# A change to a kernel

A Trainium2 kernel in Tile for eight cores. Each change is traced through the code before it is run; then its result is given, and at the end why.

## The inputs

From the reference program:

~~~python
kernel_name = 'mk_vit_tower_d1_tok_img1024_r4_e381e9'
~~~

The reference program's inputs, by name, type and shape, before any split over the cores:

~~~text
x: bfloat16 [64, 3, 96, 96]
L0_tok_W: bfloat16 [256, 768]
L0_tok_b: bfloat16 [256]
L0_tok_cls_token: bfloat16 [1, 1, 256]
L0_tok_pos_embedding: bfloat16 [1, 37, 256]
L0_attn_Wq: bfloat16 [256, 1024]
L0_attn_bq: bfloat16 [1024]
L0_attn_Wk: bfloat16 [256, 1024]
L0_attn_bk: bfloat16 [1024]
L0_attn_Wv: bfloat16 [256, 1024]
L0_attn_bv: bfloat16 [1024]
L0_attn_Wo: bfloat16 [1024, 256]
L0_attn_bo: bfloat16 [256]
L0_ffn_q_node_w: bfloat16 [15, 256]
L0_ffn_q_node_b: bfloat16 [15]
L0_ffn_q_w1: bfloat16 [16, 256, 64]
L0_ffn_q_b1: bfloat16 [16, 64]
L0_ffn_q_w2: bfloat16 [16, 64, 256]
L0_ffn_q_b2: bfloat16 [16, 256]
L0_ffn_k_node_w: bfloat16 [15, 256]
L0_ffn_k_node_b: bfloat16 [15]
L0_ffn_k_w1: bfloat16 [16, 256, 64]
L0_ffn_k_b1: bfloat16 [16, 64]
L0_ffn_k_w2: bfloat16 [16, 64, 256]
L0_ffn_k_b2: bfloat16 [16, 256]
L0_ffn_v_node_w: bfloat16 [15, 256]
L0_ffn_v_node_b: bfloat16 [15]
L0_ffn_v_w1: bfloat16 [16, 256, 64]
L0_ffn_v_b1: bfloat16 [16, 64]
L0_ffn_v_w2: bfloat16 [16, 64, 256]
L0_ffn_v_b2: bfloat16 [16, 256]
~~~

## The kernel

This version passes the check below. Lines that stand in the diff are not repeated here, as marked.

~~~python
import concourse.bass as bass
import concourse.tile as tile
from concourse import mybir
from concourse.masks import make_identity
# ... lines 5 to 23 stand in the diff
    Fi = {f: {n: ins[f"{p[2]}{f}_{n}"] for n in ("node_w", "node_b", "w1", "b1", "w2", "b2")} for f in FFN}
    with tc.sbuf_pool(name="const", bufs=1) as cp, tc.sbuf_pool(name="work", bufs=2) as wp, \
# ... lines 26 to 264 stand in the diff
            for lv in (1, 2):
                n = 2 ** lv
                cur = wp.tile([128, 6, n, 2], BF, name=f"t{lv + 1}")
                vec.tensor_tensor(cur[:, :, :, 1], prev[:], b[:, :, n - 1:2 * n - 1], OP.mult)
                vec.tensor_tensor(cur[:, :, :, 0], prev[:], cur[:, :, :, 1], OP.subtract)
                prev = cur[:].rearrange("p g n t -> p g (n t)")
            sr = wp.tile([128, 6, 8, 2, 8], BF, name="sr")
# ... lines 272 to 330 stand in the diff
            vec.tensor_tensor(sh[:], ps[:], mx[:].unsqueeze(2).to_broadcast([128, 2, 37]), OP.subtract)
# ... lines 332 to 369 stand in the diff
~~~

## The check

Each version is built for the chip and then run in the instruction-level simulator with its race detector on. The run must end, and the outputs must be finite and agree with the reference within bounds. A version can fail by a data race, a semaphore race, a deadlock, NaN or inf, wrong values, a read of memory that it has not written, or a refusal by the build. The simulator fills memory that was never written with NaN and refuses most reads of bytes that still belong to an earlier tile. Tile gives a tile its slot at its first write; tiles of one tag take their slots in the order in which the code first writes them, while other ready work may be reordered; a deadlock over slots is found when the kernel is built.

## Change 1, to the kernel above

~~~diff
--- before.py
+++ after.py
@@ -5,19 +5,21 @@
 from concourse.kernels.custom_comms.mesh import tile_mesh_allgather_device
 BF = mybir.dt.bfloat16
 F32 = mybir.dt.float32
+I32 = mybir.dt.int32
 AF = mybir.ActivationFunctionType
 OP = mybir.AluOpType
 AX = mybir.AxisListType
 CORES = ("core_a", "core_b", "hbm")
 FFN = ("q", "k", "v")
 EPS = 1e-5
+MAGIC, K1, K2 = float(0x5F1FFFF9), 2.38924456, 0.703952253
 def input_shard_spec():
     return {"x": (CORES, None, None, None)}
 def kernel(tc, ins, outs):
     nc = tc.nc
     out = outs[0][:]
     ins = {k: v[:] for k, v in ins.items()}
-    vec, act, pe, pool = nc.vector, nc.scalar, nc.tensor, nc.gpsimd
+    vec, act, pe, pool, sp = nc.vector, nc.scalar, nc.tensor, nc.gpsimd, nc.sync
     p = "L0_tok_", "L0_attn_", "L0_ffn_"
     W, Wb, cls, pos = (ins[p[0] + n] for n in ("W", "b", "cls_token", "pos_embedding"))
     A = {n: ins[p[1] + n] for n in ("Wq", "bq", "Wk", "bk", "Wv", "bv", "Wo", "bo")}
@@ -26,239 +28,251 @@
             tc.psum_pool(name="ps", bufs=8) as pp:
         def psum(shape, dt, name):
             return pp.tile(shape, dt, name=name, tag="ps")
+        xs = [cp.tile([72, 1536], BF, name=f"xs{h}") for h in range(2)]
+        xrows = ins["x"].rearrange("b c (hp ph) w -> (b c hp) (ph w)", ph=16)
+        Ws = cp.tile([128, 2, 768], BF, name="Ws")
+        rows = cp.tile([22, 128], BF, name="rows")
+        poss = cp.tile([37, 256], BF, name="poss")
+        sp.dma_start(out=xs[0][:], in_=xrows[0:72, :])
+        act.dma_start(out=xs[1][:], in_=xrows[72:144, :])
+        sp.dma_start(out=Ws[:], in_=W.rearrange("(t p) k -> p t k", p=128))
+        def rowload(q, a, b, src):
+            q.dma_start(out=rows[a:b, :], in_=src.rearrange("(t p) -> t p", p=128))
+        act.dma_start(out=poss[:], in_=pos[0])
+        rowload(act, 0, 2, Wb)
+        rowload(act, 2, 4, cls[0, 0])
+        rowload(sp, 4, 12, A["bq"])
+        rowload(sp, 12, 20, A["bk"])
+        rowload(sp, 20, 22, A["bo"])
         dummy = cp.tile([128, 1], F32, name="dummy")
         vec.memset(dummy[:], 1.0)
         dummy2 = cp.tile([128, 1], F32, name="dummy2")
-        act.activation(dummy2[:], dummy[:], AF.Ln)
-        epst = cp.tile([128, 1], F32, name="epst")
-        vec.memset(epst[:], EPS)
+        act.activation(dummy2[:], dummy[:], AF.Exp)
         ident = cp.tile([128, 128], BF, name="ident")
         make_identity(nc, ident[:])
         ident32 = cp.tile([128, 128], F32, name="ident32")
-        make_identity(nc, ident32[:])
-        ones = cp.tile([128, 128], F32, name="ones")
+        vec.tensor_copy(ident32[:], ident[:])
+        ones = cp.tile([128, 32], F32, name="ones")
         vec.memset(ones[:], 1.0 / 256.0)
-        xs = []
-        for h in range(2):
-            t = cp.tile([72, 1536], BF, name=f"xs{h}")
-            xs.append(t)
-        xrows = ins["x"].rearrange("b c (hp ph) w -> (b c hp) (ph w)", ph=16)
-        Ws = cp.tile([128, 2, 768], BF, name="Ws")
-        nc.sync.dma_start(out=xs[0][:], in_=xrows[0:72, :])
-        nc.sync.dma_start(out=Ws[:], in_=W.rearrange("(t p) k -> p t k", p=128))
-        nc.sync.dma_start(out=xs[1][:], in_=xrows[72:144, :])
-        poss = cp.tile([37, 256], BF, name="poss")
-        pool.dma_start(out=poss[:], in_=pos[0])
-        rows = cp.tile([32, 128], BF, name="rows")
-        vec.memset(rows[:], 0.0)
-        pool.dma_start(out=rows[0:2, :], in_=Wb.rearrange("(t p) -> t p", p=128))
-        pool.dma_start(out=rows[2:4, :], in_=cls[0, 0].rearrange("(t p) -> t p", p=128))
-        pool.dma_start(out=rows[4:12, :], in_=A["bq"].rearrange("(t p) -> t p", p=128))
-        pool.dma_start(out=rows[12:20, :], in_=A["bk"].rearrange("(t p) -> t p", p=128))
-        pool.dma_start(out=rows[20:22, :], in_=A["bo"].rearrange("(t p) -> t p", p=128))
-        Wt = {}
-        for n in ("Wq", "Wk", "Wv"):
-            Wt[n] = cp.tile([128, 2, 1024], BF, name=n)
-            nc.sync.dma_start(out=Wt[n][:], in_=A[n].rearrange("(c p) n -> p c n", p=128))
+        bc = cp.tile([128, 128], F32, name="bc")
+        vec.memset(bc[:], 0.5 * K2 / 32.0)
+        H = range(2)
+        xhi = [cp.tile([128, 2, 8, 64], BF, name=f"xhi{l}") for l in range(2)]
+        xlo = [cp.tile([128, 2, 8, 64], BF, name=f"xlo{l}") for l in range(2)]
+        k32 = cp.tile([128, 8, 323], F32, name="k32")
+        h2 = cp.tile([128, 2, 8, 64], F32, name="h2")
+        hidv = [cp.tile([128, 8, 4, 64], BF, name=f"hidv{h}") for h in H]
+        q2 = [cp.tile([128, 2, 175], BF, name=f"q2_{h}") for h in H]
+        P = [cp.tile([128, 2, 128], BF, name=f"P{h}") for h in H]
+        for t in xhi[:1] + xlo[:1]:
+            for c in range(2):
+                vec.memset(t[:, c, :, 37:64], 0.0)
+        vec.memset(k32[:, :, 296:323], 0.0)
+        Wt = {n: cp.tile([128, 2, 1024], BF, name=n) for n in ("Wq", "Wk", "Wv")}
+        for n in ("Wq", "Wk"):
+            sp.dma_start(out=Wt[n][:], in_=A[n].rearrange("(c p) n -> p c n", p=128))
         bvb = cp.tile([128, 1024], BF, name="bvb")
         pool.dma_start(out=bvb[:], in_=A["bv"].partition_broadcast(128))
-        Wo = cp.tile([128, 8, 256], BF, name="Wo")
-        nc.sync.dma_start(out=Wo[:], in_=A["Wo"].rearrange("(t p) n -> p t n", p=128))
+        sp.dma_start(out=Wt["Wv"][:], in_=A["Wv"].rearrange("(c p) n -> p c n", p=128))
         nws = cp.tile([45, 256], BF, name="nws")
         nbb = cp.tile([128, 45], BF, name="nbb")
         b1s = cp.tile([128, 3, 8], BF, name="b1s")
         b2x = cp.tile([128, 3, 256], BF, name="b2x")
-        pool.memset(b2x[:], 0.0)
         for i, f in enumerate(FFN):
             pool.dma_start(out=nws[15 * i:15 * i + 15, :], in_=Fi[f]["node_w"])
             pool.dma_start(out=nbb[:, 15 * i:15 * i + 15], in_=Fi[f]["node_b"].partition_broadcast(128))
+        pool.memset(b2x[:], 0.0)
+        for t in xhi[1:] + xlo[1:]:
+            for c in range(2):
+                pool.memset(t[:, c, :, 37:64], 0.0)
+        for c in range(2):
+            pool.memset(h2[:, c, :, 37:64], 0.0)
+        for i, f in enumerate(FFN):
             pool.dma_start(out=b1s[:, i, :], in_=Fi[f]["b1"].rearrange("l h -> (l h)").rearrange("(p j) -> p j", j=8))
             pool.dma_start(out=b2x[0:128:8, i, :], in_=Fi[f]["b2"])
+        for h in H:
+            pool.memset(q2[h][:, :, 148:175], 0.0)
+            pool.memset(P[h][:], 0.0)
+            for j in range(8):
+                pool.memset(hidv[h][:, j, :, 37:64], 0.0)
+        Wo = cp.tile([128, 8, 256], BF, name="Wo")
+        sp.dma_start(out=Wo[:], in_=A["Wo"].rearrange("(t p) n -> p t n", p=128))
         w1, w2 = {}, {}
         for f in FFN:
             w1[f] = cp.tile([128, 2, 1024], BF, name=f"w1{f}")
             for c in range(2):
-                nc.sync.dma_start(out=w1[f][:, c, :].rearrange("p (l h) -> p l h", l=16),
-                                  in_=Fi[f]["w1"][:, c * 128:(c + 1) * 128, :].rearrange("l p h -> p l h"))
+                sp.dma_start(out=w1[f][:, c, :].rearrange("p (l h) -> p l h", l=16),
+                             in_=Fi[f]["w1"][:, c * 128:(c + 1) * 128, :].rearrange("l p h -> p l h"))
             w2[f] = cp.tile([128, 8, 256], BF, name=f"w2{f}")
-            nc.sync.dma_start(out=w2[f][:], in_=Fi[f]["w2"].rearrange("l h o -> (l h) o").rearrange("(p j) o -> p j o", j=8))
-        rps = psum([128, 32], BF, "rps")
-        pe.transpose(rps[:], rows[:], ident[0:32, 0:32])
-        rT = cp.tile([128, 32], F32, name="rT")
-        vec.tensor_copy(rT[:], rps[:])
-        bkq = cp.tile([128, 8], F32, name="bkq")
-        vec.tensor_scalar(bkq[:], rT[:, 12:20], 0.125, None, OP.mult)
-        pps = psum([128, 2, 38], BF, "pps")
-        for t in range(2):
-            pe.transpose(pps[:, t, 0:37], poss[:, t * 128:(t + 1) * 128], ident[0:37, 0:37])
+            sp.dma_start(out=w2[f][:], in_=Fi[f]["w2"].rearrange("l h o -> (l h) o").rearrange("(p j) o -> p j o", j=8))
+        xT = cp.tile([128, 2, 144, 6], BF, name="xT")
+        WT = cp.tile([128, 2, 6, 128], BF, name="WT")
+        rT = cp.tile([128, 22], F32, name="rT")
         posb = cp.tile([128, 2, 37], F32, name="posb")
-        for t in range(2):
-            vec.tensor_scalar(posb[:, t, 1:37], pps[:, t, 1:37], rT[:, t:t + 1], None, OP.add)
-            vec.tensor_scalar(posb[:, t, 0:1], pps[:, t, 0:1], rT[:, 2 + t:3 + t], None, OP.add)
-        WT = cp.tile([128, 2, 6, 128], BF, name="WT")
-        for t in range(2):
-            wps = psum([128, 6, 128], BF, "wps")
-            for k in range(6):
-                pe.transpose(wps[:, k, :], Ws[:, t, k * 128:(k + 1) * 128], ident[:])
-            (vec.tensor_copy if t == 0 else act.copy)(WT[:, t], wps[:])
-        nps = psum([128, 2, 46], BF, "nps")
-        for c in range(2):
-            pe.transpose(nps[:, c, 0:45], nws[:, c * 128:(c + 1) * 128], ident[0:45, 0:45])
-        nwT = cp.tile([128, 2, 45], BF, name="nwT")
-        vec.tensor_copy(nwT[:], nps[:, :, 0:45])
-        nnb = cp.tile([128, 45], F32, name="nnb")
-        vec.tensor_scalar(nnb[:], nbb[:], -1.0, None, OP.mult)
-        b1c = cp.tile([128, 3, 8], F32, name="b1c")
-        vec.tensor_copy(b1c[:], b1s[:])
-        H = range(2)
-        k32 = [cp.tile([128, 8, 4, 64], F32, name=f"k32_{h}") for h in H]
-        xhi = [[cp.tile([128, 2, 4, 64], BF, name=f"xhi{l}_{h}") for h in H] for l in range(2)]
-        xlo = [[cp.tile([128, 2, 4, 64], BF, name=f"xlo{l}_{h}") for h in H] for l in range(2)]
-        h2 = [cp.tile([128, 2, 4, 64], F32, name=f"h2_{h}") for h in H]
-        hidv = [cp.tile([128, 8, 4, 64], BF, name=f"hidv{h}") for h in H]
-        M = [cp.tile([128, 3, 4, 64], BF, name=f"M{h}") for h in H]
-        q2 = [cp.tile([128, 2, 4, 64], BF, name=f"q2_{h}") for h in H]
-        P = [cp.tile([128, 2, 128], BF, name=f"P{h}") for h in H]
-        for h in H:
-            for l in range(2):
-                pool.memset(xhi[l][h][:], 0.0)
-                pool.memset(xlo[l][h][:], 0.0)
-            pool.memset(k32[h][:], 0.0)
-            pool.memset(h2[h][:], 0.0)
-            pool.memset(hidv[h][:], 0.0)
-            pool.memset(M[h][:], 0.0)
-            pool.memset(q2[h][:], 0.0)
-            pool.memset(P[h][:], 0.0)
-        def embed(h):
+        hh = cp.tile([128, 2, 8, 37], F32, name="hh")
+        def xtrans(h):
             pt = psum([128, 2, 6, 72], BF, "pt")
             xv = xs[h][:].rearrange("p (ph w) -> p ph w", w=96)
-            xp = wp.tile([72, 2, 6, 8, 16], BF, name="xp", bufs=1)
+            xp = wp.tile([72, 2, 6, 8, 16], BF, name="xp")
             for hf in range(2):
-                vec.tensor_copy(xp[:, hf], xv[:, hf * 8:(hf + 1) * 8, :].rearrange("p a (w b) -> p w a b", w=6))
+                (vec.tensor_copy, act.copy)[hf](xp[:, hf], xv[:, hf * 8:(hf + 1) * 8, :].rearrange("p a (w b) -> p w a b", w=6))
+            for hf in range(2):
                 for w in range(6):
                     pe.transpose(pt[:, hf, w, :], xp[:, hf, w].rearrange("p a b -> p (a b)"), ident[0:72, 0:72])
-            xT = wp.tile([128, 2, 72, 6], BF, name="xT")
-            vec.tensor_copy(xT[:, 0].rearrange("p x w -> p w x"), pt[:, 0])
-            act.copy(xT[:, 1].rearrange("p x w -> p w x"), pt[:, 1])
-            hh = wp.tile([128, 2, 4, 37], F32, name="hh")
-            xr = xT[:].rearrange("p f (b c q) w -> p f b c (q w)", b=4, c=3)
-            for t in range(2):
-                ps = psum([128, 4, 36], F32, "eps")
+            for hf in range(2):
+                (vec.tensor_copy, act.copy)[hf](xT[:, hf, 72 * h:72 * h + 72].rearrange("p x w -> p w x"), pt[:, hf])
+        def wtrans():
+            for t in range(2):
+                wps = psum([128, 6, 128], BF, "wps")
+                for k in range(6):
+                    pe.transpose(wps[:, k, :], Ws[:, t, k * 128:(k + 1) * 128], ident[:])
+                (act.copy, vec.tensor_copy)[t](WT[:, t], wps[:])
+        def smalls():
+            rps = psum([128, 22], BF, "rps")
+            pe.transpose(rps[:], rows[:], ident[0:22, 0:22])
+            vec.tensor_copy(rT[:], rps[:])
+            pps = psum([128, 2, 38], BF, "pps")
+            for t in range(2):
+                pe.transpose(pps[:, t, 0:37], poss[:, t * 128:(t + 1) * 128], ident[0:37, 0:37])
+            for t in range(2):
+                vec.tensor_scalar(posb[:, t, 1:37], pps[:, t, 1:37], rT[:, t:t + 1], None, OP.add)
+                vec.tensor_scalar(posb[:, t, 0:1], pps[:, t, 0:1], rT[:, 2 + t:3 + t], None, OP.add)
+                vec.tensor_copy(hh[:, t, :, 0:1], posb[:, t, 0:1].unsqueeze(1).to_broadcast([128, 8, 1]))
+        def embed():
+            xr = xT[:].rearrange("p f (b c q) w -> p f b c (q w)", b=8, c=3)
+            for t in range(2):
+                ps = psum([128, 8, 36], F32, "eps")
                 n = 0
                 for c in range(3):
                     for hf in range(2):
                         pe.matmul(ps[:], lhsT=WT[:, t, c * 2 + hf, :], rhs=xr[:, hf, :, c, :], start=n == 0, stop=n == 5)
                         n += 1
-                vec.tensor_tensor(hh[:, t, :, 1:37], ps[:], posb[:, t, 1:37].unsqueeze(1).to_broadcast([128, 4, 36]), OP.add)
-                vec.tensor_copy(hh[:, t, :, 0:1], posb[:, t, 0:1].unsqueeze(1).to_broadcast([128, 4, 1]))
-            return hh
-        def lnorm(src, l, h):
-            mps = psum([128, 4, 37], F32, "mps")
-            for t in range(2):
-                pe.matmul(mps[:], lhsT=ones[:], rhs=src(t), start=t == 0, stop=t == 1)
-            hc = wp.tile([128, 2, 4, 37], F32, name="hc")
-            sq = wp.tile([128, 2, 4, 37], F32, name="sq")
-            for t in range(2):
-                vec.tensor_tensor(hc[:, t], src(t), mps[:], OP.subtract)
-                act.activation(sq[:, t], hc[:, t], AF.Square)
-            vps = psum([128, 4, 37], F32, "vps")
-            for t in range(2):
-                pe.matmul(vps[:], lhsT=ones[:], rhs=sq[:, t], start=t == 0, stop=t == 1)
-            ly = wp.tile([128, 4, 37], F32, name="ly")
-            act.activation(ly[:], vps[:], AF.Ln, bias=epst[:])
-            y0 = wp.tile([128, 4, 37], F32, name="y0")
-            act.activation(y0[:], ly[:], AF.Exp, scale=-0.5)
-            yy = wp.tile([128, 4, 37], F32, name="yy")
-            act.activation(yy[:], y0[:], AF.Square)
-            z = wp.tile([128, 4, 37], F32, name="z")
-            vec.scalar_tensor_tensor(z[:], vps[:], EPS, yy[:], OP.add, OP.mult)
-            vec.tensor_scalar(z[:], z[:], -0.5, 1.5, OP.mult, OP.add)
-            y1 = wp.tile([128, 4, 37], F32, name="y1")
-            vec.tensor_tensor(y1[:], z[:], y0[:], OP.mult)
-            xh32 = wp.tile([128, 2, 4, 37], F32, name="xh32")
-            for t in range(2):
-                vec.tensor_tensor(xh32[:, t], hc[:, t], y1[:], OP.mult)
-                act.copy(xhi[l][h][:, t, :, 0:37], xh32[:, t])
-                vec.tensor_tensor(xlo[l][h][:, t, :, 0:37], xh32[:, t], xhi[l][h][:, t, :, 0:37], OP.subtract)
-        def qk(h):
-            q32 = wp.tile([128, 8, 4, 37], F32, name="q32")
+                vec.tensor_tensor(hh[:, t, :, 1:37], ps[:], posb[:, t, 1:37].unsqueeze(1).to_broadcast([128, 8, 36]), OP.add)
+        def ln_stats(src, g, l):
+            n = 37 * g
+            sq = wp.tile([128, 2, 4 * g, 37], F32, name=f"sq{g}", bufs=1)
+            for t in range(2):
+                act.activation(sq[:, t], src(t, 0, 4 * g), AF.Square)
+            st = psum([128, 2, g, 37], F32, "st")
+            for s in range(2):
+                for t in range(2):
+                    for k in range(4):
+                        rhs = sq[:, t, k * g:(k + 1) * g] if s else src(t, k * g, (k + 1) * g)
+                        pe.matmul(st[32 * k:32 * k + 32, s], lhsT=ones[:], rhs=rhs, start=t == 0, stop=t == 1, tile_position=(0, 32 * k))
+            st = st[:].rearrange("p s g n -> p s (g n)")
+            def tile_(name, k=1):
+                return wp.tile([128, k, n] if k > 1 else [128, n], F32, name=f"{name}{g}")
+            m2, v, y, t1, R = tile_("m2"), tile_("v"), tile_("y"), tile_("t1"), tile_("R", 2)
+            m = tile_("m")
+            vec.tensor_copy(m[:], st[:, 0])
+            vec.tensor_tensor(m2[:], m[:], m[:], OP.mult)
+            vec.scalar_tensor_tensor(v[:], st[:, 1], EPS, m2[:], OP.add, OP.subtract)
+            vec.tensor_scalar(y[:].bitcast(I32), v[:].bitcast(I32), -0.5, MAGIC, OP.mult, OP.add)
+            vec.tensor_tensor(t1[:], y[:], y[:], OP.mult)
+            vec.tensor_tensor(t1[:], t1[:], v[:], OP.mult)
+            vec.scalar_tensor_tensor(y[:], t1[:], K1, y[:], OP.subtract, OP.mult)
+            vec.scalar_tensor_tensor(t1[:], y[:], K2 * K2, y[:], OP.mult, OP.mult)
+            vec.tensor_tensor(t1[:], t1[:], v[:], OP.mult)
+            vec.scalar_tensor_tensor(R[:, 0], t1[:], 3.0, y[:], OP.subtract, OP.mult)
+            vec.scalar_tensor_tensor(R[:, 1], m[:], -1.0, R[:, 0], OP.mult, OP.mult)
+            return R
+        def ln_apply(src, R, g, l, i0):
+            bps = [psum([128, 4 * g, 37], F32, f"bps{s}") for s in range(2)]
+            for s in range(2):
+                for k in range(4):
+                    r = slice(32 * k, 32 * k + 32)
+                    pe.matmul(bps[s][:, k * g:(k + 1) * g], lhsT=bc[r, :], rhs=R[r, s], start=True, stop=True, tile_position=(32 * k, 0))
+            xa = wp.tile([128, 2, 4 * g, 37], F32, name=f"xa{g}", bufs=1)
+            for t in range(2):
+                vec.tensor_tensor(xa[:, t], src(t, 0, 4 * g), bps[0][:], OP.mult)
+                vec.tensor_tensor(xa[:, t], xa[:, t], bps[1][:], OP.add)
+                d = slice(i0, i0 + 4 * g)
+                act.copy(xhi[l][:, t, d, 0:37], xa[:, t])
+                vec.tensor_tensor(xlo[l][:, t, d, 0:37], xa[:, t], xhi[l][:, t, d, 0:37], OP.subtract)
+        q32 = cp.tile([128, 8, 8, 37], F32, name="q32")
+        def qk():
             for t in range(8):
                 for nm in ("Wq", "Wk"):
-                    ps = psum([128, 4, 37], F32, "qps")
+                    ps = psum([128, 8, 37], F32, "qps")
                     n = 0
                     for c in range(2):
                         for xx in (xhi, xlo):
-                            pe.matmul(ps[:], lhsT=Wt[nm][:, c, t * 128:(t + 1) * 128], rhs=xx[0][h][:, c, :, 0:37], start=n == 0, stop=n == 3)
+                            pe.matmul(ps[:], lhsT=Wt[nm][:, c, t * 128:(t + 1) * 128], rhs=xx[0][:, c, :, 0:37], start=n == 0, stop=n == 3)
                             n += 1
                     if nm == "Wq":
                         act.activation(q32[:, t], ps[:], AF.Identity, bias=rT[:, 4 + t:5 + t])
                     else:
-                        vec.tensor_scalar(k32[h][:, t, :, 0:37], ps[:], 0.125, bkq[:, t:t + 1], OP.mult, OP.add)
-            return q32
-        def vproj(h):
+                        vec.tensor_scalar(k32[:, t, 0:296], ps[:].rearrange("p i n -> p (i n)"), rT[:, 12 + t:13 + t], None, OP.add)
+        v32 = [cp.tile([128, 1024], F32, name=f"v32_{pr}") for pr in range(4)]
+        def vproj(pr):
+            for g in range(2):
+                ps = psum([128, 512], F32, "vps2")
+                n = 0
+                for c in range(2):
+                    for xx in (xhi, xlo):
+                        lt = xx[0][:, c, 2 * pr:2 * pr + 2, :].rearrange("p i n -> p (i n)")
+                        pe.matmul(ps[:], lhsT=lt, rhs=Wt["Wv"][:, c, g * 512:(g + 1) * 512], start=n == 0, stop=n == 3)
+                        n += 1
+                vec.tensor_tensor(v32[pr][:, g * 512:(g + 1) * 512], ps[:], bvb[:, g * 512:(g + 1) * 512], OP.add)
+        def scores(pr):
+            ps = [psum([128, 8, 37], F32, f"sps{e}") for e in range(2)]
+            for t in range(8):
+                for i in range(2):
+                    a = (2 * pr + i) * 37
+                    for e in range(2):
+                        r = slice(64 * e, 64 * e + 64)
+                        pe.matmul(ps[e][64 * i:64 * i + 64, t, :], lhsT=k32[r, t, a:a + 64], rhs=q32[r, t, 2 * pr + i, :], start=True, stop=True)
             res = []
-            for pr in range(2):
-                v32 = wp.tile([128, 1024], F32, name=f"v32_{pr}")
-                for g in range(2):
-                    ps = psum([128, 512], F32, "vps2")
-                    n = 0
-                    for c in range(2):
-                        for xx in (xhi, xlo):
-                            lt = xx[0][h][:, c, 2 * pr:2 * pr + 2, :].rearrange("p i n -> p (i n)")
-                            pe.matmul(ps[:], lhsT=lt, rhs=Wt["Wv"][:, c, g * 512:(g + 1) * 512], start=n == 0, stop=n == 3)
-                            n += 1
-                    vec.tensor_tensor(v32[:, g * 512:(g + 1) * 512], ps[:], bvb[:, g * 512:(g + 1) * 512], OP.add)
-                res.append(v32)
+            for e in range(2):
+                s = wp.tile([128, 8, 37], F32, name=f"s32_{e}")
+                act.activation(s[:], ps[e][:], AF.Copy, scale=0.125)
+                res.append(s)
             return res
-        def scores(h, q32):
-            s32 = {}
-            for pr in range(2):
-                ps = [psum([128, 8, 37], F32, f"sps{e}") for e in range(2)]
-                for t in range(8):
-                    for i in range(2):
-                        for e in range(2):
-                            r = slice(64 * e, 64 * e + 64)
-                            pe.matmul(ps[e][64 * i:64 * i + 64, t, :], lhsT=k32[h][r, t, 2 * pr + i, :], rhs=q32[r, t, 2 * pr + i, :], start=True, stop=True)
-                for e in range(2):
-                    s = wp.tile([128, 8, 37], F32, name=f"s32_{pr}{e}")
-                    act.copy(s[:], ps[e][:])
-                    s32[pr, e] = s
-            return s32
-        def attnv(h, s32, v32):
-            ohi = wp.tile([128, 8, 4, 37], BF, name="ohi")
-            olo = wp.tile([128, 8, 4, 37], BF, name="olo")
-            for pr in range(2):
-                ps = [psum([128, 8, 37], F32, f"ops{i}") for i in range(2)]
-                for t in range(8):
-                    for i in range(2):
-                        for e in range(2):
-                            r = slice(64 * i, 64 * i + 37)
-                            c0 = (2 * t + e) * 64
-                            pe.matmul(ps[i][64 * e:64 * e + 64, t, :], lhsT=v32[pr][r, c0:c0 + 64], rhs=s32[pr, e][r, t, :], start=True, stop=True)
+        ohi = [cp.tile([128, 8, 4, 37], BF, name=f"ohi{h}") for h in H]
+        olo = [cp.tile([128, 8, 4, 37], BF, name=f"olo{h}") for h in H]
+        def attnv(pr, s32):
+            ps = [psum([128, 8, 37], F32, f"ops{i}") for i in range(2)]
+            for t in range(8):
                 for i in range(2):
-                    act.copy(ohi[:, :, 2 * pr + i, :], ps[i][:])
-                    vec.tensor_tensor(olo[:, :, 2 * pr + i, :], ps[i][:], ohi[:, :, 2 * pr + i, :], OP.subtract)
-            return ohi, olo
-        def wo(h, hh, ohi, olo):
+                    for e in range(2):
+                        r = slice(64 * i, 64 * i + 37)
+                        c0 = (2 * t + e) * 64
+                        pe.matmul(ps[i][64 * e:64 * e + 64, t, :], lhsT=v32[pr][r, c0:c0 + 64], rhs=s32[e][r, t, :], start=True, stop=True)
+            h, q = divmod(pr, 2)
+            for i in range(2):
+                act.copy(ohi[h][:, :, 2 * q + i, :], ps[i][:])
+                vec.tensor_tensor(olo[h][:, :, 2 * q + i, :], ps[i][:], ohi[h][:, :, 2 * q + i, :], OP.subtract)
+        def wo(h):
             for c in range(2):
                 ps = psum([128, 4, 37], F32, "wops")
                 n = 0
                 for t in range(8):
                     for o in (ohi, olo):
-                        pe.matmul(ps[:], lhsT=Wo[:, t, c * 128:(c + 1) * 128], rhs=o[:, t], start=n == 0, stop=n == 15)
+                        pe.matmul(ps[:], lhsT=Wo[:, t, c * 128:(c + 1) * 128], rhs=o[h][:, t], start=n == 0, stop=n == 15)
                         n += 1
-                vec.scalar_tensor_tensor(h2[h][:, c, :, 0:37], ps[:], rT[:, 20 + c:21 + c], hh[:, c], OP.add, OP.add)
-        def route(h):
-            sp = psum([128, 2, 45], F32, "sp")
-            for pr in range(2):
+                vec.scalar_tensor_tensor(h2[:, c, 4 * h:4 * h + 4, 0:37], ps[:], rT[:, 20 + c:21 + c], hh[:, c, 4 * h:4 * h + 4], OP.add, OP.add)
+        nwT = cp.tile([128, 2, 45], BF, name="nwT")
+        nnb = cp.tile([128, 45], F32, name="nnb")
+        b1c = cp.tile([128, 3, 8], F32, name="b1c")
+        def node_setup():
+            nps = psum([128, 2, 46], BF, "nps")
+            for c in range(2):
+                pe.transpose(nps[:, c, 0:45], nws[:, c * 128:(c + 1) * 128], ident[0:45, 0:45])
+            vec.tensor_copy(nwT[:], nps[:, :, 0:45])
+            pool.tensor_scalar(nnb[:], nbb[:], -1.0, None, OP.mult)
+            pool.tensor_copy(b1c[:], b1s[:])
+        def bits(h):
+            sps = psum([128, 2, 45], F32, "sp")
+            for q in range(2):
                 n = 0
                 for c in range(2):
                     for xx in (xhi, xlo):
-                        lt = xx[1][h][:, c, 2 * pr:2 * pr + 2, :].rearrange("p i n -> p (i n)")
-                        pe.matmul(sp[:, pr, :], lhsT=lt, rhs=nwT[:, c, :], start=n == 0, stop=n == 3)
+                        a = 4 * h + 2 * q
+                        lt = xx[1][:, c, a:a + 2, :].rearrange("p i n -> p (i n)")
+                        pe.matmul(sps[:, q, :], lhsT=lt, rhs=nwT[:, c, :], start=n == 0, stop=n == 3)
                         n += 1
             b = wp.tile([128, 6, 15], BF, name="bits")
-            vec.tensor_tensor(b[:].rearrange("p (r f) n -> p r (f n)", f=3), sp[:], nnb[:].unsqueeze(1).to_broadcast([128, 2, 45]), OP.is_ge)
+            vec.tensor_tensor(b[:].rearrange("p (r f) n -> p r (f n)", f=3), sps[:], nnb[:].unsqueeze(1).to_broadcast([128, 2, 45]), OP.is_ge)
             prev = wp.tile([128, 6, 2], BF, name="t1")
             vec.tensor_copy(prev[:, :, 1], b[:, :, 0])
             vec.tensor_scalar(prev[:, :, 0], b[:, :, 0], -1.0, 1.0, OP.mult, OP.add)
@@ -272,59 +286,70 @@
             pb = prev.unsqueeze(3).to_broadcast([128, 6, 8, 8])
             vec.tensor_tensor(sr[:, :, :, 1, :], pb, b[:, :, 7:15].unsqueeze(3).to_broadcast([128, 6, 8, 8]), OP.mult)
             vec.tensor_tensor(sr[:, :, :, 0, :], pb, sr[:, :, :, 1, :], OP.subtract)
-            for pr in range(2):
+            return sr
+        M = [cp.tile([128, 3, 4, 64], BF, name=f"M{h}") for h in H]
+        def mask(h, sr):
+            for q in range(2):
                 mp = psum([128, 3, 128], BF, "mp")
                 for f in range(3):
-                    pe.transpose(mp[:, f, :], sr[:, 3 * pr + f].rearrange("p a b c -> p (a b c)"), ident[:])
-                act.copy(M[h][:, :, 2 * pr:2 * pr + 2, 0:37], mp[:].rearrange("p f (i n) -> p f i n", i=2)[:, :, :, 0:37])
-        def ffn(h):
-            k2 = wp.tile([128, 2, 4, 37], BF, name="k2")
-            v2 = []
-            for i, f in enumerate(FFN):
-                if f == "v":
-                    hid = hidv[h][:, :, :, 0:37]
+                    pe.transpose(mp[:, f, :], sr[:, 3 * q + f].rearrange("p a b c -> p (a b c)"), ident[:])
+                act.copy(M[h][:, :, 2 * q:2 * q + 2, :].rearrange("p f i n -> p f (i n)"), mp[:])
+        k2 = [cp.tile([128, 2, 4, 37], BF, name=f"k2_{h}") for h in H]
+        v2 = [cp.tile([128, 256], BF, name=f"v2_{pr}") for pr in range(4)]
+        def up(h, i):
+            f = FFN[i]
+            if f == "v":
+                hid = hidv[h][:, :, :, 0:37]
+            else:
+                hid = wp.tile([128, 8, 4, 37], BF, name="hid")[:]
+            rl = wp.tile([128, 8, 4, 37], BF, name="rl")
+            w1v = w1[f][:].rearrange("p c (q j) -> p c q j", j=8)
+            for j in range(8):
+                ps = psum([128, 4, 37], F32, "hps")
+                for c in range(2):
+                    pe.matmul(ps[:], lhsT=w1v[:, c, :, j], rhs=xhi[1][:, c, 4 * h:4 * h + 4, 0:37], start=c == 0, stop=c == 1)
+                if j % 4 == 2:
+                    vec.tensor_scalar(rl[:, j], ps[:], b1c[:, i, j:j + 1], 0.0, OP.add, OP.max)
                 else:
-                    hid = wp.tile([128, 8, 4, 37], BF, name="hid")[:]
-                rl = wp.tile([128, 8, 4, 37], BF, name="rl")
-                w1v = w1[f][:].rearrange("p c (q j) -> p c q j", j=8)
-                for j in range(8):
-                    ps = psum([128, 4, 37], F32, "hps")
-                    for c in range(2):
-                        pe.matmul(ps[:], lhsT=w1v[:, c, :, j], rhs=xhi[1][h][:, c, :, 0:37], start=c == 0, stop=c == 1)
                     act.activation(rl[:, j], ps[:], AF.Relu, bias=b1c[:, i, j:j + 1])
-                    vec.tensor_tensor(hid[:, j], rl[:, j], M[h][:, i, :, 0:37], OP.mult)
-                if f != "v":
-                    for c in range(2):
-                        ps = psum([128, 4, 37], F32, "ups")
-                        pe.matmul(ps[:], lhsT=b2x[:, i, c * 128:(c + 1) * 128], rhs=M[h][:, i, :, 0:37], start=True, stop=False)
-                        for j in range(8):
-                            pe.matmul(ps[:], lhsT=w2[f][:, j, c * 128:(c + 1) * 128], rhs=hid[:, j], start=False, stop=j == 7)
-                        act.copy(q2[h][:, c, :, 0:37] if f == "q" else k2[:, c], ps[:])
-                else:
-                    for pr in range(2):
-                        s2 = slice(2 * pr, 2 * pr + 2)
-                        ps = psum([128, 256], F32, "u2ps")
-                        pe.matmul(ps[:], lhsT=M[h][:, i, s2, :].rearrange("p i n -> p (i n)"), rhs=b2x[:, i, :], start=True, stop=False)
-                        for j in range(8):
-                            pe.matmul(ps[:], lhsT=hidv[h][:, j, s2, :].rearrange("p i n -> p (i n)"), rhs=w2[f][:, j, :], start=False, stop=j == 7)
-                        vv = wp.tile([128, 257], BF, name=f"v2_{pr}")
-                        act.copy(vv[:, 0:256], ps[:])
-                        vec.memset(vv[:, 256:257], 1.0)
-                        v2.append(vv)
-            return k2, v2
-        def final(h, k2, v2):
-            mine = cp.tile([128, 2, 256], BF, name=f"mine{h}")
-            ht = wp.tile([128, 2, 256], F32, name="ht")
-            for pr in range(2):
+            return hid, rl
+        def domask(h, i, hr):
+            hid, rl = hr
+            for j in range(8):
+                vec.tensor_tensor(hid[:, j], rl[:, j], M[h][:, i, :, 0:37], OP.mult)
+        def down(h, i, hr):
+            f = FFN[i]
+            hid = hr[0]
+            if f != "v":
+                for c in range(2):
+                    ps = psum([128, 4, 37], F32, "ups")
+                    pe.matmul(ps[:], lhsT=b2x[:, i, c * 128:(c + 1) * 128], rhs=M[h][:, i, :, 0:37], start=True, stop=False)
+                    for j in range(8):
+                        pe.matmul(ps[:], lhsT=w2[f][:, j, c * 128:(c + 1) * 128], rhs=hid[:, j], start=False, stop=j == 7)
+                    act.copy(q2[h][:, c, 0:148] if f == "q" else k2[h][:, c].rearrange("p i n -> p (i n)"), ps[:].rearrange("p i n -> p (i n)"))
+            else:
+                for q in range(2):
+                    s2 = slice(2 * q, 2 * q + 2)
+                    ps = psum([128, 256], F32, "u2ps")
+                    pe.matmul(ps[:], lhsT=M[h][:, i, s2, :].rearrange("p i n -> p (i n)"), rhs=b2x[:, i, :], start=True, stop=False)
+                    for j in range(8):
+                        pe.matmul(ps[:], lhsT=hidv[h][:, j, s2, :].rearrange("p i n -> p (i n)"), rhs=w2[f][:, j, :], start=False, stop=j == 7)
+                    (act.copy if q == 0 else vec.tensor_copy)(v2[2 * h + q][:], ps[:])
+        ht = [cp.tile([128, 2, 256], F32, name=f"ht{h}") for h in H]
+        def h2trans(h):
+            for q in range(2):
+                a = 4 * h + 2 * q
                 tp = psum([128, 256], F32, "tp")
                 for c in range(2):
-                    pe.transpose(tp[:, c * 128:(c + 1) * 128], h2[h][:, c, 2 * pr:2 * pr + 2, :].rearrange("p i n -> p (i n)"), ident32[:])
-                act.copy(ht[:, pr], tp[:])
+                    pe.transpose(tp[:, c * 128:(c + 1) * 128], h2[:, c, a:a + 2, :].rearrange("p i n -> p (i n)"), ident32[:])
+                act.copy(ht[h][:, q], tp[:])
+        def softmax(h):
             ps = psum([128, 2, 37], F32, "s2ps")
-            for pr in range(2):
+            for q in range(2):
                 for i in range(2):
+                    a = (2 * q + i) * 37
                     for c in range(2):
-                        pe.matmul(ps[64 * i:64 * i + 64, pr, :], lhsT=q2[h][:, c, 2 * pr + i, :], rhs=k2[:, c, 2 * pr + i, :], start=c == 0, stop=c == 1)
+                        pe.matmul(ps[64 * i:64 * i + 64, q, :], lhsT=q2[h][:, c, a:a + 64], rhs=k2[h][:, c, 2 * q + i, :], start=c == 0, stop=c == 1)
             mx = wp.tile([128, 2], F32, name="mx")
             vec.tensor_reduce(mx[:], ps[:], AX.X, OP.max)
             sh = wp.tile([128, 2, 37], F32, name="sh")
@@ -332,38 +357,86 @@
             for i in range(2):
                 r = slice(64 * i, 64 * i + 64)
                 act.activation(P[h][r, :, 64 * i:64 * i + 37], sh[r], AF.Exp, scale=1.0 / 16.0)
-            for pr in range(2):
-                tp = psum([128, 128], BF, "ptp")
-                pe.transpose(tp[:], P[h][:, pr, :], ident[:])
-                PT = wp.tile([128, 128], BF, name="PT")
-                act.copy(PT[:], tp[:])
-                op = psum([128, 257], F32, "fps")
-                pe.matmul(op[:], lhsT=PT[:], rhs=v2[pr][:], start=True, stop=True)
-                ri = wp.tile([128, 1], F32, name="ri")
-                vec.reciprocal(ri[:], op[:, 256:257])
-                vec.scalar_tensor_tensor(mine[:, pr, :], op[:, 0:256], ri[:], ht[:, pr], OP.mult, OP.add)
-            every = cp.tile([128, 8, 512], BF, name=f"every{h}")
-            tile_mesh_allgather_device(tc, every[:], mine[:].rearrange("p r d -> p (r d)"), "R P F -> S P R F", replica_groups=[list(range(8))])
-            ov = out.rearrange("(r hf pr i) n d -> r hf pr i n d", r=8, hf=2, pr=2)
+            ri = wp.tile([128, 2], F32, name="ri")
+            vec.tensor_reduce(ri[:], P[h][:], AX.X, OP.add)
+            vec.reciprocal(ri[:], ri[:])
+            return ri
+        def ptrans(h):
+            PT = wp.tile([128, 2, 128], BF, name="PT")
+            tp = psum([128, 2, 128], BF, "ptp")
+            for q in range(2):
+                pe.transpose(tp[:, q], P[h][:, q, :], ident[:])
+            vec.tensor_copy(PT[:], tp[:])
+            return PT
+        ov = out.rearrange("(r hf pr i) n d -> hf pr i n r d", r=8, hf=2, pr=2)
+        def final(h, PT, ri, q):
+            mine = cp.tile([128, 256], BF, name=f"mine{h}{q}")
+            op = psum([128, 256], F32, "fps")
+            pe.matmul(op[:], lhsT=PT[:, q], rhs=v2[2 * h + q][:], start=True, stop=True)
+            vec.scalar_tensor_tensor(mine[:], op[:], ri[:, q:q + 1], ht[h][:, q], OP.mult, OP.add)
+            every = cp.tile([128, 8, 256], BF, name=f"every{h}{q}")
+            tile_mesh_allgather_device(tc, every[:], mine[:], "R P F -> S P R F", replica_groups=[list(range(8))])
             for i in range(2):
-                for r in range(8):
-                    nc.sync.dma_start(out=ov[r, h, :, i, :, :].rearrange("pr n d -> n pr d"),
-                                      in_=every[64 * i:64 * i + 37, r, :].rearrange("p (pr d) -> p pr d", pr=2))
-        hh = [embed(h) for h in H]
-        for h in H:
-            lnorm(lambda t, h=h: hh[h][:, t], 0, h)
-        st = []
-        for h in H:
-            q32 = qk(h)
-            st.append((q32, vproj(h)))
-        oo = []
-        for h in H:
-            s32 = scores(h, st[h][0])
-            oo.append(attnv(h, s32, st[h][1]))
-        for h in H:
-            wo(h, hh[h], *oo[h])
-            lnorm(lambda t, h=h: h2[h][:, t, :, 0:37], 1, h)
-        for h in H:
-            route(h)
-            k2, v2 = ffn(h)
-            final(h, k2, v2)
+                sp.dma_start(out=ov[h, q, i], in_=every[64 * i:64 * i + 37])
+        xtrans(0)
+        wtrans()
+        xtrans(1)
+        smalls()
+        embed()
+        src1 = lambda t, a, b: hh[:, t, a:b]
+        R = ln_stats(src1, 2, 0)
+        ln_apply(src1, R, 2, 0, 0)
+        qk()
+        node_setup()
+        srcA = lambda t, a, b: h2[:, t, a:b, 0:37]
+        srcB = lambda t, a, b: h2[:, t, 4 + a:4 + b, 0:37]
+        vproj(0)
+        vproj(1)
+        s0 = scores(0)
+        s1 = scores(1)
+        vproj(2)
+        attnv(0, s0)
+        attnv(1, s1)
+        vproj(3)
+        s2 = scores(2)
+        wo(0)
+        s3 = scores(3)
+        RA = ln_stats(srcA, 1, 1)
+        attnv(2, s2)
+        attnv(3, s3)
+        ln_apply(srcA, RA, 1, 1, 0)
+        wo(1)
+        h2trans(0)
+        srA = bits(0)
+        hq = up(0, 0)
+        RB = ln_stats(srcB, 1, 1)
+        mask(0, srA)
+        domask(0, 0, hq)
+        hk = up(0, 1)
+        ln_apply(srcB, RB, 1, 1, 4)
+        domask(0, 1, hk)
+        down(0, 0, hq)
+        srB = bits(1)
+        down(0, 1, hk)
+        hv = up(0, 2)
+        mask(1, srB)
+        domask(0, 2, hv)
+        h2trans(1)
+        riA = softmax(0)
+        hq = up(1, 0)
+        domask(1, 0, hq)
+        down(0, 2, hv)
+        PT = ptrans(0)
+        hk = up(1, 1)
+        domask(1, 1, hk)
+        down(1, 0, hq)
+        final(0, PT, riA, 0)
+        final(0, PT, riA, 1)
+        down(1, 1, hk)
+        hv = up(1, 2)
+        domask(1, 2, hv)
+        riB = softmax(1)
+        PT = ptrans(1)
+        down(1, 2, hv)
+        final(1, PT, riB, 0)
+        final(1, PT, riB, 1)
~~~

### Trace

1. Hunks, in order.
   - Header: `I32`, `MAGIC`, `K1`, `K2` and the alias `sp`.
   - Setup: loads on `sp`/`act`, `rows` cut to 22 partitions, `ones` cut to [128, 32], new `bc`; pad-only memsets replace whole-tile memsets.
   - Embed: one `xT`, `hh`, `xhi`, `xlo` for eight images.
   - LayerNorm: `ln_stats` and `ln_apply` with `tile_position`, PSUM tiles `st` and `bps0`/`bps1`.
   - Attention: `k32` [128, 8, 323], scale moved into `scores`, per-pair `v32`.
   - Routing, FFN: `M` copied whole, `up`/`domask`/`down` split.
   - Final: row sum `ri`, four gathers, regrouped stores, new call order.

2. Pads. Is any removed memset still needed?
   - `k32[r, t, a:a + 64]` has a = 0, 37, ..., 259; the last slice ends at 323, and `vec.memset(k32[:, :, 296:323], 0.0)` fills the tail.
   - `q2` slices start at 0, 37, 74, 111; the last ends at 175 and 148:175 is memset.
   - Overlapping rows hold the next image's finite values, and `attnv` reads only 37 rows per image.
   - `xhi`, `xlo`, `h2` and `hidv` have columns 37:64 cleared. `M` is now written whole from `mp`, whose pad tokens come from zero `xhi` columns, so it is finite.
   - Rows 37 to 63 of `P` get finite exponentials; its other columns keep the memset zeros. Everything read has a writer.

3. Small setup transposes. `rows` is filled by 0:2, 2:4, 4:12, 12:20 and 20:22, and the transpose uses `ident[0:22, 0:22]`. The odd counts 37 and 45 go into rows of 38 and 46 two-byte slots, so the extra half-word falls in a spare slot.

4. Embedding. 144 = 8·3·6 matches `(b c q)`; `eps` is 8·36·4 = 1152 bytes, `pt` is 2·6·72·2 = 1728, `qps` is 1184. All fit a 2048-byte bank.

5. `ln_stats`, g = 2. `st` is 2·2·37·4 = 592 bytes, one bank. For s = 0, t = 0, k = 0..3 writes partitions 0:32, 32:64, 64:96, 96:128 with start; t = 1 then accumulates. Could one start clear another open group? The four k groups lie in separate quadrants. The s = 1 start clears bits of the s = 0 columns only after that sum is complete, and the Trainium skill's PSUM page says bits are cleared, not data. K is 128 throughout, so these are column tiles, which that page allows to share a bank on disjoint partitions. Accumulation is sound.

6. Reciprocal root. The first step leaves y' = (v·y² − K1)·y, which is −y1/K2. Then `K2 * K2` restores y1², and R0 = (v·y1² − 3)·y' = (3 − v·y1²)·y1/K2. Each of 32 equal rows is weighted by `0.5 * K2 / 32.0`, summing to 0.5·y1·(3 − v·y1²). R1 = −m·R0. The int32 seed goes through fp32 and loses a few low bits only. Values agree with the formula.

7. `ln_apply`, g = 2. Each `bps{s}` is [128, 8, 37] fp32, 1184 bytes, hence one bank. The writing line is `pe.matmul(bps[s][:, k * g:(k + 1) * g], lhsT=bc[r, :], rhs=R[r, s], start=True, stop=True, tile_position=(32 * k, 0))`.
   - k = 0: SBUF partitions 0:32, row tile 0, columns 0:74 of the bank, all 128 output partitions.
   - k = 1: partitions 32:64, row tile 32, columns 74:148, same bank and all four quadrants.
   - k = 3: partitions 96:128, row tile 96, columns 222:296, same bank.
   What keeps these four apart in time? They depend only on `R`, use different row groups and are issued back to back. No instruction stands between them and no data passes from one to the next.

8. Does queue order close it? The Trainium skill's TensorE page states that MATMULs in distinct row groups run concurrently, with starts about 4 ns apart. Completion in program order therefore does not keep their write streams apart: each streams 74 columns. The PSUM page says different row tiles cannot access the same bank at the same time, that software must synchronise them, and that two such writes into one bank × quadrant raise the collision error at 4 or more fp32 columns. Disjoint columns do not help. Tile gives two TensorE instructions queue order only, so it adds no wait here. The question stays open as a real conflict.

9. Contrast with other row-tiled code. In `scores` row half e writes `ps[e]`; in `attnv` row half i writes `ps[i]`. Each row tile there has its own bank. `bps` is indexed by s, not by k, so that separation is missing. It recurs with g = 1: 37 columns per k, in two later calls.

10. Operand form in the same line: the output view is [128, g, 37] and `R[r, s]` is [32, 37·g]. Element counts agree (74 or 37). The printed lines do not show whether the builder compares the ranks.

11. Slots. `s32_e` has two buffers: s0 and s1, then s2 after `attnv(1, s1)`, then s3. `hid` and `rl` take their third tile after the first's readers: `domask(0, 0, hq)` precedes `up(0, 2)`, and `down(0, 0, hq)` precedes `up(1, 0)`. `sq1` and `xa1` have one buffer, with readers inside the same call. `R1` has two, for `RA` and `RB`. No cycle appears.

12. Space and operands. Const comes to about 163,000 bytes and work to about 40,000, some 203,000 of about 212,800 per partition. Pool touches only SBUF tiles; each Vector line has at most one PSUM tensor input.

13. Output. `ov[h, q, i]` is [37, 8, 256], matching `every[64 * i:64 * i + 37]`. `ri` sums the same bf16 `P` that is multiplied, so the division is consistent. The gather helper's body is not printed.

14. Weighing. Values, pads, slots and space close. The one access left unordered is step 7's: four row tiles into one bank, first met at the first `ln_apply` and repeated each time. The rank mismatch is less certain. The forecast is a PSUM bank conflict, with some chance that the detector treats TensorE's queue order as enough.

Verdict before the run: it fails with a data race (chance of passing: 40 in 100).

### Result

The version failed with a data race.

~~~text
concourse.bass_interp.WorkerRaceCondition: Worker process crashed during simulation: 1 (exit code 1), 2 (exit code 1), 3 (exit code 1), 4 (exit code 1), 5 (exit code 1), 6 (exit code 1), 7 (exit code 1), 8 (exit code 1)
Worker 1 raised bass_rust.PsumBankConflict: PSUM bank conflict (core 0): PE WRITE(bps0_361) and the earlier PE WRITE(bps0_361) both use PSUM bank 7, partitions 0-31, and nothing orders them: the earlier instruction is PE instruction #119 and engine PE is only synchronized with PE instructions through #118. PSUM collision: two Tensor Engine matmuls from different row tiles (stationary operands at SBUF partitions 0 and 32, tiling mode 32x128) write the same PSUM bank quadrant (partitions 0-127 and 0-127) without ordering. The PE array runs different row tiles of one tiling mode concurrently; on  [cut]
Prior Instruction I-363 :  PE Matmult wait:S[DVE_88]>=33 out=[dt.float32@bps0_361_set:[[296, 128], [1, 74]]] in=[dt.float32@R2_348_set:[[148, 32], [1, 74]], dt.float32@bc_130_set:[[128, 32], [1, 128]]] start_tensor_calc=True stop_tensor_calc=True tile_size=(32, 128) tile_position=(0, 0)  layer=timed_kernel
Current Instruction I-364 :  PE Matmult out=[dt.float32@bps0_361_set+74:[[296, 128], [1, 74]]] in=[dt.float32@R2_348_set+4736:[[148, 32], [1, 74]], dt.float32@bc_130_set+4096:[[128, 32], [1, 128]]] start_tensor_calc=True stop_tensor_calc=True tile_size=(32, 128) tile_position=(32, 0)  layer=timed_kernel
Prior Instruction Traceback:
File "kernel.py", line 388, in kernel
ln_apply(src1, R, 2, 0, 0)
File "kernel.py", line 184, in ln_apply
pe.matmul(bps[s][:, k * g:(k + 1) * g], lhsT=bc[r, :], rhs=R[r, s], start=True, stop=True, tile_position=(32 * k, 0))
~~~

## Trying a fix

Steps 7 and 8 found it. Instructions I-363 and I-364 are the k = 0 and k = 1 matmuls into `bps0`, from stationary partitions 0 and 32, both in bank 7. A repair has to leave one row tile per bank; zero-padded weights over 128 rows supply that.

~~~diff
--- before.py
+++ after.py
@@ -55,6 +55,8 @@
         ones = cp.tile([128, 32], F32, name="ones")
         vec.memset(ones[:], 1.0 / 256.0)
-        bc = cp.tile([128, 128], F32, name="bc")
-        vec.memset(bc[:], 0.5 * K2 / 32.0)
+        bc = cp.tile([128, 4, 128], F32, name="bc")
+        vec.memset(bc[:], 0.0)
+        for k in range(4):
+            vec.memset(bc[32 * k:32 * k + 32, k, :], 0.5 * K2 / 32.0)
         H = range(2)
         xhi = [cp.tile([128, 2, 8, 64], BF, name=f"xhi{l}") for l in range(2)]
@@ -181,6 +183,5 @@
             for s in range(2):
                 for k in range(4):
-                    r = slice(32 * k, 32 * k + 32)
-                    pe.matmul(bps[s][:, k * g:(k + 1) * g], lhsT=bc[r, :], rhs=R[r, s], start=True, stop=True, tile_position=(32 * k, 0))
+                    pe.matmul(bps[s][:, k * g:(k + 1) * g], lhsT=bc[:, k, :], rhs=R[:, s], start=True, stop=True)
             xa = wp.tile([128, 2, 4 * g, 37], F32, name=f"xa{g}", bufs=1)
             for t in range(2):
~~~

All four matmuls now span rows 0 to 127, so queue order suffices. Block k of `bc` weights only its own 32 rows; the others add zero times finite values, because `R` is written on all 128 partitions. `bc` grows by 1536 bytes, to about 204,500 of about 212,800. No PSUM tile is added. The race ended the run at the first `ln_apply`, so attention, routing and the four gathers remain untested and could hide a second fault. Chance of passing: 80 in 100.

The patched version passed the check.

The pass confirms that the full-height matmuls close the conflict at every `ln_apply` call and that 1536 more bytes fit; the patched version was not run on a chip. It cures the fault: each bank has one row tile. It gives up the row tiling of the broadcast; `ones` column tiling in `ln_stats` stays. One row tile per bank is not the only possible repair, as the try put it: a wait that orders each row tile's writes after the previous row tile's would also answer the rule. A PSUM tile per row tile would be another mend. It needs four tiles, one for each k, since the two matmuls of one k use the same row tile and can share a bank: with g = 2 they fill 2·2·37·4 = 592 bytes.

## Why change 1 failed

The deciding rule is stated by the message and by the Trainium skill's PSUM page: different row tiles may not write one bank × quadrant at the same time, and software must order them. Before the change `lnorm` multiplied by the full [128, 128] `ones`, so its statistics came out on all partitions through full-height matmuls, and no row-tiled broadcast existed.

A chip would be harmed: the page measured error 1004 for such writes at 4 or more fp32 columns, and these have 74, or 37 in the later calls. This kernel itself was not run on a chip.

The trace in hindsight. The forecast was right. Steps 7 and 8 decide the case: the shared bank, and queue order rejected as protection. Step 9 rightly set `scores` and `attnv` apart.

Recounted, these hold: 1184, 592, 1152 and 1728 bytes, the column ranges 0:74, 74:148 and 222:296, the slices ending at 323 and 175, and the root's algebra.

Step 10 left the rank mismatch open. The result settles it for g = 2, since I-363 was built with 74 columns out and 74 in; the patched version keeps the same pair of ranks for both values of g and passed. Step 14's doubt, that the detector might accept queue order, is settled too. Step 13 left the gather helper's body unjudged; the patched version keeps that call.

To carry over. When a change adds matmuls with a row `tile_position`, list the bank and quadrants each row tile writes; different row tiles of one tiling mode that write the same bank × quadrant conflict, even at disjoint columns, unless a wait or an explicit drain orders the writes, and TensorE queue order alone does not.
